# Paired-image input loads, start-up polynomial in the idle PSUM banks, and a reworked g projection with a bias-seeded accumulator

A Trainium2 kernel in Tile, reviewed for correctness before it was run.

## The reference

~~~python
import numpy as np
import jax
import jax.numpy as jnp
def _softmax(x, axis=-1):
    return jax.nn.softmax(x, axis=axis)
def _gelu(x):
    return jax.nn.gelu(x, approximate=True)
def _silu(x):
    return jax.nn.silu(x)
def _sigmoid(x):
    return jax.nn.sigmoid(x)
def _layernorm(x, axis=-1, eps=1e-5):
    m = jnp.mean(x, axis=axis, keepdims=True)
    v = jnp.var(x, axis=axis, keepdims=True)
    return (x - m) / jnp.sqrt(v + eps)
def _scatter_add(tgt, idx, src, axis=0):
    return tgt.at[idx].add(src)
def _segment_sum(src, seg, n):
    return jax.ops.segment_sum(src, seg, n)
kernel_name = 'mk_conv_seq_d2_conv_nchw64_685f7f'
def setup_inputs(seed: int = 0):
    np.random.seed(seed)
    _w = jnp.asarray
    def _rec_inputs():
        import jax
        import jax.numpy as jnp
        _gk = jax.random.key(seed)
        x = -0.0002023 + 1 * jax.random.normal(jax.random.fold_in(_gk, 1), (32, 64, 56, 56), jnp.float32)
        return x
    x = _rec_inputs()
    def _L0_conv_setup():
        import jax, jax.numpy as jnp
        import numpy as np
        G = 8
        CPG = 8
        C = G * CPG
        OC2 = CPG * (CPG + 1) // 2
        OC3 = CPG * (CPG + 1) * (CPG + 2) // 6
        CONV3_SCALE = 0.1
        _I2, _J2 = np.triu_indices(CPG)
        _T3 = np.array([(i, j, k) for i in range(CPG) for j in range(i, CPG) for k in range(j, CPG)], dtype=np.int32)
        _I3, _J3, _K3 = (_T3[:, 0], _T3[:, 1], _T3[:, 2])
        key = jax.random.key(seed)
        ks = jax.random.split(key, 5)
        B, H, W = (32, 56, 56)
        inp = jax.random.normal(ks[0], (B, C, H, W), dtype=jnp.float32)
        W2 = jax.random.normal(ks[1], (G, CPG, OC2), dtype=jnp.float32) * (1.0 / np.sqrt(OC2))
        b2 = jax.random.normal(ks[2], (C,), dtype=jnp.float32) * 0.01
        W3 = jax.random.normal(ks[3], (G, CPG, OC3), dtype=jnp.float32) * (1.0 / np.sqrt(OC3))
        b3 = jax.random.normal(ks[4], (C,), dtype=jnp.float32) * 0.01
        beta2 = jnp.ones((1, C, 1, 1), dtype=jnp.float32)
        beta3 = jnp.ones((1, C, 1, 1), dtype=jnp.float32)
        return {'inp': inp, 'W2': W2, 'b2': b2, 'W3': W3, 'b3': b3, 'beta2': beta2, 'beta3': beta3}
    _L0_conv_all = _L0_conv_setup()
    _L0_conv_in = {k: v for k, v in _L0_conv_all.items() if k in ('W2', 'b2', 'W3', 'b3', 'beta2', 'beta3', )}
    del _L0_conv_all
    def _L1_conv_setup():
        import jax, jax.numpy as jnp
        import numpy as np
        N, C, H, W = (8, 64, 56, 56)
        NL_C = 0.5
        EPS = 1e-05
        def _bn(x, gamma, beta, mean, var):
            inv = jax.lax.rsqrt(var + EPS)
            return (x - mean[:, None, None]) * (inv * gamma)[:, None, None] + beta[:, None, None]
        key = jax.random.key(seed)
        ks = jax.random.split(key, 11)
        l = jax.random.normal(ks[0], (N, C, H, W), jnp.float32)
        w_inside = jax.random.normal(ks[1], (C, C, 1, 1), jnp.float32) * 0.1
        gamma1 = jax.random.normal(ks[2], (C,), jnp.float32)
        beta1 = jax.random.normal(ks[3], (C,), jnp.float32)
        mean1 = jax.random.normal(ks[4], (C,), jnp.float32)
        var1 = jax.random.uniform(ks[5], (C,), jnp.float32, 0.5, 1.5)
        w_dw = jax.random.normal(ks[6], (C, 1, 3, 3), jnp.float32) * 0.1
        gamma2 = jax.random.normal(ks[7], (C,), jnp.float32)
        beta2 = jax.random.normal(ks[8], (C,), jnp.float32)
        mean2 = jax.random.normal(ks[9], (C,), jnp.float32)
        var2 = jax.random.uniform(ks[10], (C,), jnp.float32, 0.5, 1.5)
        return dict(l=l, w_inside=w_inside, gamma1=gamma1, beta1=beta1, mean1=mean1, var1=var1, w_dw=w_dw, gamma2=gamma2, beta2=beta2, mean2=mean2, var2=var2)
    _L1_conv_all = _L1_conv_setup()
    _L1_conv_in = {k: v for k, v in _L1_conv_all.items() if k in ('w_inside', 'gamma1', 'beta1', 'mean1', 'var1', 'w_dw', 'gamma2', 'beta2', 'mean2', 'var2', )}
    del _L1_conv_all
    return {
        "x": x,
        "L0_conv_W2": _L0_conv_in["W2"],
        "L0_conv_b2": _L0_conv_in["b2"],
        "L0_conv_W3": _L0_conv_in["W3"],
        "L0_conv_b3": _L0_conv_in["b3"],
        "L0_conv_beta2": _L0_conv_in["beta2"],
        "L0_conv_beta3": _L0_conv_in["beta3"],
        "L1_conv_w_inside": _L1_conv_in["w_inside"],
        "L1_conv_gamma1": _L1_conv_in["gamma1"],
        "L1_conv_beta1": _L1_conv_in["beta1"],
        "L1_conv_mean1": _L1_conv_in["mean1"],
        "L1_conv_var1": _L1_conv_in["var1"],
        "L1_conv_w_dw": _L1_conv_in["w_dw"],
        "L1_conv_gamma2": _L1_conv_in["gamma2"],
        "L1_conv_beta2": _L1_conv_in["beta2"],
        "L1_conv_mean2": _L1_conv_in["mean2"],
        "L1_conv_var2": _L1_conv_in["var2"],
    }
def reference(x, L0_conv_W2, L0_conv_b2, L0_conv_W3, L0_conv_b3, L0_conv_beta2, L0_conv_beta3, L1_conv_w_inside, L1_conv_gamma1, L1_conv_beta1, L1_conv_mean1, L1_conv_var1, L1_conv_w_dw, L1_conv_gamma2, L1_conv_beta2, L1_conv_mean2, L1_conv_var2):
    import jax
    import jax.numpy as jnp
    def _L0_conv_ref(inp, W2, b2, W3, b3, beta2, beta3):
        import jax, jax.numpy as jnp
        import numpy as np
        G = 8
        CPG = 8
        C = G * CPG
        OC2 = CPG * (CPG + 1) // 2
        OC3 = CPG * (CPG + 1) * (CPG + 2) // 6
        CONV3_SCALE = 0.1
        _I2, _J2 = np.triu_indices(CPG)
        _T3 = np.array([(i, j, k) for i in range(CPG) for j in range(i, CPG) for k in range(j, CPG)], dtype=np.int32)
        _I3, _J3, _K3 = (_T3[:, 0], _T3[:, 1], _T3[:, 2])
        B, Ch, H, Wd = inp.shape
        x = inp.reshape(B, G, CPG, H, Wd)
        p2 = x[:, :, _I2] * x[:, :, _J2]
        y2 = jnp.einsum('bgihw,goi->bgohw', p2, W2).reshape(B, Ch, H, Wd) + b2[None, :, None, None]
        p3 = x[:, :, _I3] * x[:, :, _J3] * x[:, :, _K3]
        y3 = jnp.einsum('bgihw,goi->bgohw', p3, W3).reshape(B, Ch, H, Wd) + b3[None, :, None, None]
        return inp + y2 * beta2 + y3 * beta3 * CONV3_SCALE
    def _L1_conv_ref(l, w_inside, gamma1, beta1, mean1, var1, w_dw, gamma2, beta2, mean2, var2):
        import jax, jax.numpy as jnp
        import numpy as np
        N, C, H, W = (8, 64, 56, 56)
        NL_C = 0.5
        EPS = 1e-05
        def _bn(x, gamma, beta, mean, var):
            inv = jax.lax.rsqrt(var + EPS)
            return (x - mean[:, None, None]) * (inv * gamma)[:, None, None] + beta[:, None, None]
        n, n_in, h, w = l.shape
        c_red = int(NL_C * n_in)
        g = jax.lax.conv_general_dilated(l, w_inside, (1, 1), 'VALID', dimension_numbers=('NCHW', 'OIHW', 'NCHW'))
        g = jnp.clip(_bn(g, gamma1, beta1, mean1, var1), 0.0, 6.0)
        theta = l[:, :c_red]
        f = jnp.einsum('niab,nicd->nabcd', theta, theta)
        f = jax.nn.softmax(f.reshape(n, h * w, h, w), axis=1)
        f = jax.nn.softmax(f.reshape(n, h * w, h * w), axis=2)
        f = f.reshape(n, h, w, h, w)
        out = jnp.einsum('nabcd,nicd->niab', f, g)
        out = out / h * w
        out = jax.lax.conv_general_dilated(out, w_dw, (1, 1), ((1, 1), (1, 1)), dimension_numbers=('NCHW', 'OIHW', 'NCHW'), feature_group_count=n_in)
        out = _bn(out, gamma2, beta2, mean2, var2)
        return out + l
    def _gn(v, G=32, eps=1e-5):
        B_, C_, H_, W_ = v.shape
        g = v.reshape(B_, G, C_ // G, H_, W_)
        m = jnp.mean(g, axis=(2, 3, 4), keepdims=True)
        s = jnp.var(g, axis=(2, 3, 4), keepdims=True)
        return ((g - m) / jnp.sqrt(s + eps)).reshape(v.shape)
    def _ln_c(v, eps=1e-6):
        m = jnp.mean(v, axis=1, keepdims=True)
        s = jnp.var(v, axis=1, keepdims=True)
        return (v - m) / jnp.sqrt(s + eps)
    def _ln_t(v, eps=1e-5):
        m = jnp.mean(v, axis=-1, keepdims=True)
        s = jnp.var(v, axis=-1, keepdims=True)
        return (v - m) / jnp.sqrt(s + eps)
    def _to_tokens(v):
        B_, C_, H_, W_ = v.shape
        return v.reshape(B_, C_, H_ * W_).transpose(0, 2, 1)
    def _from_tokens(t, like):
        B_, C_, H_, W_ = like.shape
        return t.transpose(0, 2, 1).reshape(B_, C_, H_, W_)
    x = _L0_conv_ref(x, L0_conv_W2, L0_conv_b2, L0_conv_W3, L0_conv_b3, L0_conv_beta2, L0_conv_beta3)
    x = _L1_conv_ref(x, L1_conv_w_inside, L1_conv_gamma1, L1_conv_beta1, L1_conv_mean1, L1_conv_var1, L1_conv_w_dw, L1_conv_gamma2, L1_conv_beta2, L1_conv_mean2, L1_conv_var2)
    return x
_drawn_inputs = setup_inputs
def setup_inputs(seed=0):
    import zlib
    import numpy as np
    out = dict(_drawn_inputs(seed))
    spreads = {'L0_conv_beta2': (1.0, 0.2), 'L0_conv_beta3': (1.0, 0.6)}
    factors = {'L0_conv_b2': 8.0,
     'L0_conv_b3': 54.061,
     'L1_conv_var1': 184.369,
     'L1_conv_w_inside': 13.028,
     'L1_conv_mean1': 8.694}
    for name, (base, spread) in spreads.items():
        noise = np.random.default_rng([zlib.crc32(name.encode()), seed]).standard_normal(out[name].shape)
        drawn = base * np.exp(spread * noise) if base else spread * noise
        out[name] = jnp.asarray(drawn.astype(out[name].dtype))
    for name, factor in factors.items():
        out[name] = (out[name] * factor).astype(out[name].dtype)
    return out
~~~

## The kernel before

This version passed the check below.

~~~python
from contextlib import ExitStack
import numpy as np
import concourse.bass as bass
import concourse.tile as tile
from concourse import mybir
from concourse._compat import with_exitstack
FP = mybir.dt.float32
AF = mybir.ActivationFunctionType
ALU = mybir.AluOpType
AX = mybir.AxisListType
PSUM = bass.MemoryType.PSUM
G = 8
CPG = 8
C = G * CPG
CRED = C // 2
H = W = 56
N = H * W
CH = 7 * W
NCH = N // CH
HALF = NCH // 2
QT = 128
NQ = N // QT
TAIL = N - NQ * QT
BANK = 512
QB = 32
QW = N // 4
NBL = -(-QW // QB)
CG = C + 1
PER = BANK // CG
NK = 3
AUX = (NBL - NK * PER) * CG
NPC = -(-N // (BANK - AUX))
PCH = -(-N // NPC)
PCS = [(p, min(PCH, N - p)) for p in range(0, N, PCH)]
NROT = 6
EXT = CPG + NROT - 1
GM = 3
EPS = 1e-5
CONV3_SCALE = 0.1
STEPS = [
    (0, [0, 2, 4, 5]),
    (1, [0, 2, 4, 1]),
    (2, [0, 2, 4, 5]),
    (3, [0, 2, 4, 1]),
    (4, []),
]
NSLOT = 4
NRND = 5
NPROD = sum(1 + len(bs) for _, bs in STEPS)
PERM = np.array([(h * 4 + gl) * CPG + i for h in range(2) for i in range(CPG) for gl in range(4)])
COLS = ["b2", "beta2_0", "b3", "beta3_0", "gamma2", "beta2", "mean2", "var2"]
ROWS = ["beta2_0", "beta3_0", "gamma1", "beta1", "mean1", "var1"]
@with_exitstack
def tile_poly_conv_attention(
    ctx: ExitStack,
    tc: tile.TileContext,
    x: bass.AP,
    wpoly: bass.AP,
    wi: bass.AP,
    wd: bass.AP,
    cols: bass.AP,
    rows: bass.AP,
    out: bass.AP,
):
    nc = tc.nc
    B = out.shape[0]
    NP = B // 2
    IT = 2 * NQ + 1
    before = {}
    def pin(i):
        i = getattr(i, "ins", i)
        if i.engine in before:
            tc.add_manual_dep(
                i,
                before[i.engine],
                mybir.DependencyInfo(mybir.DependencyClass.NoSync, mybir.DependencyReason.DATA),
                reason="order",
            )
        before[i.engine] = i.name
    class Pinned:
        def __init__(self, eng):
            self.eng = eng
        def __getattr__(self, op):
            f = getattr(self.eng, op)
            def call(*args, **kw):
                i = f(*args, **kw)
                pin(i)
                return i
            return call
    pe, dve, act, pool, sync = map(Pinned, (nc.tensor, nc.vector, nc.scalar, nc.gpsimd, nc.sync))
    const = ctx.enter_context(tc.tile_pool(name="const", bufs=1))
    xp = ctx.enter_context(tc.tile_pool(name="xp", bufs=2))
    prp = ctx.enter_context(tc.tile_pool(name="prp", bufs=8))
    yp = ctx.enter_context(tc.tile_pool(name="yp", bufs=1))
    thp = ctx.enter_context(tc.tile_pool(name="thp", bufs=1))
    ep = ctx.enter_context(tc.tile_pool(name="ep", bufs=5))
    rp = ctx.enter_context(tc.tile_pool(name="rp", bufs=1))
    sp = ctx.enter_context(tc.tile_pool(name="sp", bufs=5))
    ps = ctx.enter_context(tc.tile_pool(name="ps", bufs=1, space=PSUM))
    pa = ctx.enter_context(tc.tile_pool(name="pa", bufs=1, space=PSUM))
    px = ctx.enter_context(tc.tile_pool(name="px", bufs=1, space=PSUM))
    wq = const.tile([128, NRND, 2, 32], FP, name="wq")
    w4 = const.tile([128, 128], FP, name="w4")
    at = 0
    for s, (_, bs) in enumerate(STEPS):
        for h in range(2) if s < NSLOT else ():
            act.dma_start(
                out=wq[s::NSLOT, :, h, :],
                in_=wpoly[h * 32 : h * 32 + 32, at : at + NRND, h * 32 : h * 32 + 32],
            )
        if s == NSLOT:
            act.dma_start(out=w4, in_=wpoly[:, at, :])
        at += 1 + len(bs)
    colt = const.tile([128, len(COLS)], FP, name="colt")
    wdt = const.tile([128, 9], FP, name="wdt")
    wit = const.tile([128, C], FP, name="wit")
    rowt = const.tile([128, len(ROWS), C], FP, name="rowt")
    act.dma_start(out=rowt, in_=rows.partition_broadcast(128))
    for half in (0, C):
        act.dma_start(out=colt[half : half + C, :], in_=cols)
        act.dma_start(out=wdt[half : half + C, :], in_=wd)
        act.dma_start(out=wit[half : half + C, :], in_=wi)
    ax = px.tile([128, BANK], FP, name="ax")
    dve.memset(ax, 0.0)
    tt = const.tile([128, N], FP, name="tt")
    gq = const.tile([128, 2, NQ, 2, CG], FP, name="gq")
    gx = const.tile([128, 2, CG], FP, name="gx")
    pool.memset(gq[:, :, :, :, C:].rearrange("p a q j c -> p (a q j) c"), 1.0)
    pool.memset(gx[:, :, C:], 1.0)
    def col(name):
        return colt[:, COLS.index(name) : COLS.index(name) + 1]
    def row(name):
        return rowt[:, ROWS.index(name), :]
    def rsqrt_eps(name, var, n):
        v = const.tile([128, n], FP, name=f"v_{name}")
        dve.tensor_scalar(v, var, EPS, None, ALU.add)
        s = const.tile([128, n], FP, name=f"s_{name}")
        act.activation(s, v, AF.Sqrt)
        r = const.tile([128, n], FP, name=f"r_{name}")
        dve.reciprocal(r, s)
        h = const.tile([128, n], FP, name=f"h_{name}")
        dve.tensor_tensor(h, r, r, ALU.mult)
        dve.tensor_tensor(h, h, v, ALU.mult)
        dve.tensor_scalar(h, h, -0.5, 1.5, ALU.mult, ALU.add)
        dve.tensor_tensor(r, r, h, ALU.mult)
        return r
    b3row = const.tile([128, C], FP, name="b3row")
    dve.tensor_scalar(b3row, row("beta3_0"), CONV3_SCALE, None, ALU.mult)
    for k in range(NRND):
        by = row("beta2_0") if k == 0 else b3row
        w = wq[:, k, :, :].rearrange("p h o -> p (h o)")
        dve.tensor_tensor(w, w, by, ALU.mult)
    for half in (0, C):
        w = w4[:, half : half + C]
        dve.tensor_tensor(w, w, row("beta2_0"), ALU.mult)
    bias0 = const.tile([128, 1], FP, name="bias0")
    dve.tensor_tensor(bias0, col("b3"), col("beta3_0"), ALU.mult)
    dve.tensor_scalar(bias0, bias0, CONV3_SCALE, None, ALU.mult)
    t0 = const.tile([128, 1], FP, name="t0")
    dve.tensor_tensor(t0, col("b2"), col("beta2_0"), ALU.mult)
    dve.tensor_tensor(bias0, bias0, t0, ALU.add)
    s1 = rsqrt_eps("bn1", row("var1"), C)
    dve.tensor_tensor(s1, s1, row("gamma1"), ALU.mult)
    dve.tensor_tensor(wit, wit, s1, ALU.mult)
    bias1 = const.tile([128, C], FP, name="bias1")
    dve.tensor_tensor(bias1, row("mean1"), s1, ALU.mult)
    dve.tensor_tensor(bias1, row("beta1"), bias1, ALU.subtract)
    bias1r = const.tile([128, GM, C], FP, name="bias1r")
    for k in range(GM):
        dve.tensor_copy(bias1r[:, k, :], bias1)
    s2 = rsqrt_eps("bn2", col("var2"), 1)
    dve.tensor_tensor(s2, s2, col("gamma2"), ALU.mult)
    dve.tensor_scalar(wdt, wdt, s2, W / H, ALU.mult, ALU.mult)
    bias2 = const.tile([128, 1], FP, name="bias2")
    dve.tensor_tensor(bias2, col("mean2"), s2, ALU.mult)
    dve.tensor_tensor(bias2, col("beta2"), bias2, ALU.subtract)
    yt = yp.tile([128, 2, N], FP, name="y")
    ys = [yt[:, p, :] for p in range(2)]
    prods = {}
    NB = 8
    BR = H // NB
    stored = set()
    LOADS = {
        "0": [(0, 1, 0, 0)],
        "a": [(0, 1, 0, 1)],
        "2": [(0, 1, 2, 0)],
        "4": [(0, 1, 4, 0)],
        "b": [(0, 2, 5, 0), (1, 2, 1, 0)],
    }
    ROOM = {"q": 8, "pr": 17, "xc": 2}
    taken = dict.fromkeys(ROOM, 0)
    def products(n, c, ks, eng):
        p0, w = PCS[c]
        ident = f"{n}_{c}_{ks[0]}"
        def load(name, k):
            t = xp.tile(
                [128, PCH], FP, name=f"x{name}_{ident}_{k}",
                tag="x0" if name == "0" else "xs", bufs=5 if name == "0" else 8,
            )
            for s0, every, d, grow in LOADS[name]:
                src = bass.AP(
                    x.tensor,
                    ((4 * n + k) * EXT + d) * 4 * N + p0,
                    [[N, 32], [grow * 4 * N, NSLOT // every], [1, w]],
                )
                sync.dma_start(out=t[s0::every, :w] if every > 1 else t[:, :w], in_=src)
            return t[:, :w]
        x0 = {}
        rounds = [{}]
        both = []
        prods[n, c, ks] = rounds, both
        yield "q", len(ks)
        for k in ks:
            x0[k] = load("0", k)
            xa = load("a", k)
            q = prp.tile([128, PCH], FP, name=f"q_{ident}_{k}", tag="q", bufs=ROOM["q"])[:, :w]
            eng.tensor_tensor(q, x0[k], xa, ALU.mult)
            rounds[0][k] = q
        for r, of in enumerate(("0", "2", "4", "b")):
            rounds.append({})
            yield "pr", len(ks)
            for k in ks:
                xr = x0[k] if of == "0" else load(of, k)
                p = prp.tile([128, PCH], FP, name=f"p_{ident}_{k}_{r}", tag="pr", bufs=ROOM["pr"])[:, :w]
                eng.tensor_tensor(p, rounds[0][k], xr, ALU.mult)
                rounds[-1][k] = p
        at = slice(ks[0] * 32, ks[-1] * 32 + 32)
        yield "xc", 1
        yield "pr", 1
        for d in (0, 4):
            t = xp.tile([128, PCH], FP, name=f"xc{d}_{ident}", tag=f"xc{d}", bufs=ROOM["xc"])
            for k in ks:
                src = bass.AP(x.tensor, ((4 * n + k) * EXT + d) * 4 * N + p0, [[N, 32], [1, w]])
                sync.dma_start(out=t[k * 32 : k * 32 + 32, :w], in_=src)
            both.append(t[at, :w])
        p4 = prp.tile([128, PCH], FP, name=f"p4_{ident}", tag="pr", bufs=ROOM["pr"])[at, :w]
        eng.tensor_tensor(p4, both[0], both[1], ALU.mult)
        rounds.append({k: p4 for k in ks})
    feeds = []
    def advance():
        while feeds:
            gen, need = feeds[0]
            if need is None:
                need = next(gen, False)
                if need is False:
                    feeds.pop(0)
                    continue
            feeds[0] = gen, need
            tag, m = need
            if taken[tag] + m > ROOM[tag]:
                return
            taken[tag] += m
            feeds[0] = gen, None
    def feed(n, c, ks, eng):
        feeds.append((products(n, c, ks, eng), None))
    def clear():
        dve.memset(ax[:, AUX:], 0.0)
    def poly(n, c, ks, rs):
        p0, w = PCS[c]
        rounds = prods[n, c, ks][0]
        at = slice(ks[0] * 32, ks[-1] * 32 + 32)
        for r in rs:
            for k in ks:
                pe.matmul(
                    out=ax[k * 32 : k * 32 + 32, AUX : AUX + w],
                    lhsT=wq[:, r, k % 2, :] if r < NRND else w4[at, k * 32 : k * 32 + 32],
                    rhs=rounds[r][k],
                    start=False,
                    stop=(r == NRND),
                    skip_group_check=True,
                )
            taken["pr" if r else "q"] -= 1 if r == NRND else len(ks)
    def poly_out(n, c, ks):
        p0, w = PCS[c]
        at = slice(ks[0] * 32, ks[-1] * 32 + 32)
        assert all((n - 2, b) in stored for b in range(NB) if n > 1 and b * BR * W < p0 + w)
        xc = prods.pop((n, c, ks))[1][0]
        taken["xc"] -= 1
        dve.scalar_tensor_tensor(
            ys[n % 2][at, p0 : p0 + w], ax[at, AUX : AUX + w], bias0[at], xc, ALU.add, ALU.add
        )
    ths = {}
    def load_theta(b):
        y = ys[b // 2 % 2]
        p0 = (b % 2) * C
        th = thp.tile([128, N], FP, name=f"th_{b}", tag=f"th{b % 2}")
        for r in range(4):
            sync.dma_start(out=th[r * 32 : r * 32 + 32, :], in_=y[p0 : p0 + CRED, :])
        ths[b] = th
    def g_in(n, qs, j):
        y = ys[n % 2]
        kr = slice(j * C, j * C + C)
        for i, q in enumerate(qs):
            pr = slice(0, 128) if q < NQ else kr
            pe.matmul(
                out=ax[pr, AUX + i * C : AUX + i * C + C],
                lhsT=y[kr, q * QT : min(N, q * QT + QT)],
                rhs=wit[kr, :],
                start=False,
                stop=True,
                skip_group_check=True,
            )
    def g_out(n, qs, j):
        if qs[0] < NQ:
            m = len(qs)
            dst = gq[:, n % 2, qs[0] : qs[0] + m, j, :C]
            src = ax[:, AUX : AUX + m * C].rearrange("p (q c) -> p q c", c=C)
            by = bias1r[:, :m, :]
        else:
            at = slice(j * C, j * C + C)
            dst, src, by = gx[at, n % 2, :C], ax[at, AUX : AUX + C], bias1[at, :]
        dve.tensor_tensor(dst, src, by, ALU.add)
        dve.tensor_scalar(dst, dst, 0.0, 6.0, ALU.max, ALU.min)
    def tile_at(t):
        n, r = divmod(t, IT)
        return n, (0 if r < NQ else 2 if r == NQ else 1), r % (NQ + 1)
    es = {}
    stats = {}
    avs = {}
    def scores(t, half):
        n, kind, q = tile_at(t)
        if half == 0:
            es[t] = ep.tile([128, N], FP, name=f"e_{t}", tag="e")
            mx = sp.tile([128, 2], FP, name=f"mx_{t}", tag="mx")
            nm = sp.tile([128, 1], FP, name=f"nm_{t}", tag="nm")
            z = sp.tile([128, 1], FP, name=f"z_{t}", tag="z")
            rz = sp.tile([128, 1], FP, name=f"rz_{t}", tag="rz")
            stats[t] = mx, nm, z, rz
        p = ps.tile([128, HALF, BANK], FP, name=f"ps_{t}_{half}", tag="ps")
        for j in range(HALF):
            r = j * 32
            c = half * HALF + j
            for i in (0, 1) if kind == 2 else (kind,):
                th = ths[2 * n + i][r : r + CRED, :]
                o0, k0, m = (i * C, NQ * QT, TAIL) if kind == 2 else (0, q * QT, QT)
                pe.matmul(
                    out=p[o0 : o0 + m, j, :CH],
                    lhsT=th[:, k0 : k0 + m],
                    rhs=th[:, bass.ts(c, CH)],
                    start=True,
                    stop=True,
                )
        e = es[t][:, half * HALF * CH : (half + 1) * HALF * CH]
        dve.tensor_scalar(
            e.rearrange("p (j c) -> p j c", c=CH), p[:, :, :CH], 1.0, None, ALU.mult, ALU.max,
            accum_out=stats[t][0][:, half : half + 1],
        )
    def first_softmax(t):
        mx, nm, z, _ = stats[t]
        dve.tensor_reduce(nm, mx, AX.X, ALU.max, negate=True)
        act.activation(es[t], es[t], AF.Exp, bias=nm, scale=1.0, accum_out=z)
    def second_softmax(t):
        _, _, z, rz = stats.pop(t)
        dve.reciprocal(rz, z)
        act.activation(es[t], es[t], AF.Exp, scale=rz)
    def block(av, i):
        if i < NK * PER:
            return av[:, i // PER, i % PER * CG : (i % PER + 1) * CG]
        return ax[:, (i - NK * PER) * CG : (i - NK * PER + 1) * CG]
    def attend(t, b, part):
        n, kind, q = tile_at(t)
        e = es[t]
        rows_ = slice((b % 2) * C, (b % 2) * C + C) if kind == 2 else slice(0, 128)
        g = gx[rows_, n % 2, :] if kind == 2 else gq[:, n % 2, q, kind, :]
        first = kind == b % 2 == 0 and q == 0 or kind == 2 and b % 2 == 1
        last = kind == 2 and b % 2 == 0 or kind == b % 2 == 1 and q == NQ - 1
        if first and part == 0:
            avs[b] = pa.tile([128, NK, BANK], FP, name=f"av_{b}", tag="av")
        for i in range(0, 2 * PER) if part == 0 else range(2 * PER, NBL):
            o = block(avs[b], i)
            for j in range(4):
                q0 = j * QW + min(i * QB, QW - QB)
                pe.matmul(
                    out=o[j * 32 : j * 32 + 32, :],
                    lhsT=e[rows_, q0 : q0 + QB],
                    rhs=g,
                    start=first and i < NK * PER and i % PER == 0,
                    stop=last,
                    skip_group_check=True,
                )
    nums = {}
    def take(b, k):
        if k == 0:
            nums[b] = rp.tile([128, 2, NBL, QB], FP, name=f"num_{b}", tag="num")
        i0, i1 = k * PER, min(NBL, (k + 1) * PER)
        src = avs[b][:, k, :] if k < NK else ax
        src = src[:, : (i1 - i0) * CG].rearrange("p (i c) -> p i c", c=CG)
        rd = sp.tile([128, PER, 1], FP, name=f"rd_{b}_{k}", tag="rd")[:, : i1 - i0, :]
        dve.reciprocal(rd, src[:, :, C:])
        dve.tensor_tensor(
            nums[b][:, :, i0:i1, :],
            src[:, :, :C].rearrange("p i (h c) -> p h i c", h=2),
            rd.unsqueeze(1).to_broadcast([128, 2, i1 - i0, QB]),
            ALU.mult,
        )
        if k == NK:
            dve.memset(ax[:, :AUX], 0.0)
            del avs[b]
    def turn(b, h):
        if h == 0:
            tr = rp.tile([128, 2, QW], FP, name=f"tr_{b}", tag="tr")
            nums[b] = nums[b], tr
        num, tr = nums[b]
        dve.transpose(
            tr[:, h, : QW - QW % QB], num[:, h, : NBL - 1, :].rearrange("p i c -> p (i c)")
        )
        dve.transpose(tr[:, h, QW - QB :], num[:, h, NBL - 1, :])
    def place(b):
        _, tr = nums.pop(b)
        for h in range(2):
            o0 = (b % 2) * C + h * 32
            for j in range(4):
                sync.dma_start(
                    out=tt[o0 : o0 + 32, bass.ts(j, QW)], in_=tr[j * 32 : j * 32 + 32, h, :]
                )
    TAPS = [(4, 1, 1)] + [(k, *divmod(k, 3)) for k in range(9) if k != 4]
    def conv_step(n, i):
        b, i = divmod(i, 9)
        k, dy, dx = TAPS[i]
        y = ys[n % 2]
        blk = y[:, bass.ts(b, BR * W)]
        if i == 0:
            dve.tensor_scalar(blk, blk, bias2, None, ALU.add)
        r0, r1 = max(b * BR, 1 - dy), min(b * BR + BR, H + 1 - dy)
        x0, x1 = max(0, 1 - dx), min(W, W + 1 - dx)
        yr = y.rearrange("p (r w) -> p r w", w=W)[:, r0:r1, x0:x1]
        tr = tt.rearrange("p (r w) -> p r w", w=W)
        dve.scalar_tensor_tensor(
            yr,
            tr[:, r0 + dy - 1 : r1 + dy - 1, x0 + dx - 1 : x1 + dx - 1],
            wdt[:, k : k + 1],
            yr,
            ALU.mult,
            ALU.add,
        )
        if i == 8:
            stored.add((n, b))
            sync.dma_start(
                out=out[2 * n : 2 * n + 2].rearrange("b c n -> (b c) n")[:, bass.ts(b, BR * W)],
                in_=blk,
            )
    beside = {}
    def put(t, at, what):
        beside.setdefault((t, at), []).append(what)
    def run(t, at):
        for f in beside.pop((t, at), []):
            f()
    LAG = 3
    ALL, ONE, TWO = (0, 1, 2, 3), (0, 1), (2, 3)
    last = NP * IT
    def unit(hs, todo, out_):
        def go():
            todo()
            if out_ is not None:
                out_()
                clear()
        put(hs // 2, f"aux{hs % 2}", go)
    def poly_unit(n, c, ks, slots):
        per = (NRND + 1) // len(slots)
        for i, hs in enumerate(slots):
            rs = range(i * per, i * per + per)
            unit(
                hs,
                lambda rs=rs: poly(n, c, ks, rs),
                (lambda: poly_out(n, c, ks)) if i == len(slots) - 1 else None,
            )
    def g_unit(n, qs, j, hs):
        unit(hs, lambda: g_in(n, qs, j), lambda: g_out(n, qs, j))
    GS = [list(range(q, min(q + GM, NQ))) for q in range(0, NQ, GM)] + [[NQ]]
    def ready(qs):
        end = min(N, (qs[-1] + 1) * QT)
        return next(c for c, (p, w) in enumerate(PCS) if p + w >= end)
    put(-1, "aux0", lambda: [feed(0, c, ONE, dve) for c in range(NPC)])
    for c in range(NPC):
        for r in range(NRND + 1):
            put(-1, "aux0", advance)
            put(-1, "aux0", lambda c=c, r=r: poly(0, c, ONE, [r]))
        put(-1, "aux0", advance)
        put(-1, "aux0", lambda c=c: poly_out(0, c, ONE))
        put(-1, "aux0", clear)
        if c == NPC - 1:
            put(-1, "aux0", lambda: load_theta(0))
        for qs in GS:
            if ready(qs) == c:
                g_unit(0, qs, 0, -2)
    put(0, "feed", lambda: [feed(0, c, TWO, pool) for c in range(NPC)])
    for c in range(NPC):
        poly_unit(0, c, TWO, [2 * c + 2, 2 * c + 3])
    put(NPC + 1, "loads", lambda: load_theta(1))
    for i, qs in enumerate(GS):
        g_unit(0, qs, 1, 2 * NPC + 2 + i)
    for n in range(NP):
        base = n * IT
        if n:
            put(base + 2, "loads", lambda n=n: load_theta(2 * n + 1))
        if n + 1 < NP:
            todo = []
            for c in range(NPC):
                todo += [(c, i) for i in range(3)]
                todo += [(qs, j) for qs in GS for j in range(2) if ready(qs) == c]
            hs0 = 2 * base + (2 * NPC + 2 + len(GS) if n == 0 else 20)
            hs1 = 2 * (base + IT) - 3
            at = [hs0 + i * (hs1 - hs0) // (len(todo) - 1) for i in range(len(todo))]
            slots = {}
            for what, hs in zip(todo, at):
                if isinstance(what[0], int):
                    slots.setdefault(what[0], []).append(hs)
            for what, hs in zip(todo, at):
                if isinstance(what[0], list):
                    g_unit(n + 1, *what, hs)
                elif what[1] == 0:
                    poly_unit(n + 1, what[0], ALL, slots[what[0]])
            put(slots[NPC - 1][-1] // 2 + 1, "loads", lambda n=n: load_theta(2 * n + 2))
            put(
                base + (NPC if n == 0 else 3), "feed",
                lambda n=n: [feed(n + 1, c, ALL, pool) for c in range(NPC)],
            )
        for b, end in ((2 * n, base + NQ), (2 * n + 1, base + IT - 1)):
            t = end + LAG
            put(t + 2, "gap0", lambda b=b: turn(b, 0))
            put(t + 2, "gap1", lambda b=b: turn(b, 1))
            put(t + 3 if b % 2 else base + 43, "loads", lambda b=b: place(b))
        t = base + IT + LAG + 4
        for i in range(9 * NB):
            k = i // 3 if i < 27 else 9 + (i - 27) // 2
            put(t + k, "gap1" if (i % 3 == 2 if i < 27 else i % 2 == 0) else "gap0",
                lambda n=n, i=i: conv_step(n, i))
    run(-1, "aux0")
    t = 0
    while t < last + LAG or beside:
        u = t - LAG
        new, old = t < last, 0 <= u < last
        todo = []
        if old:
            n, kind, q = tile_at(u)
            todo = [2 * n, 2 * n + 1] if kind == 2 else [2 * n + kind]
        run(t, "loads")
        run(t, "feed")
        advance()
        if new:
            scores(t, 0)
        run(t, "gap0")
        if old:
            attend(u, todo[0], 0)
        run(t, "aux0")
        if new:
            scores(t, 1)
            first_softmax(t)
        if 0 <= t - 1 < last:
            second_softmax(t - 1)
        run(t, "gap1")
        if old:
            attend(u, todo[0], 1)
        run(t, "aux1")
        if old and (kind == 2 or kind == 1 and q == NQ - 1):
            for k in range(NK + 1):
                if kind == 2 or k < 2:
                    take(todo[0], k)
                else:
                    put(t + 1, "gap0", lambda b=todo[0], k=k: take(b, k))
        if len(todo) == 2:
            attend(u, todo[1], 0)
            attend(u, todo[1], 1)
        if old:
            del es[u]
        t += 1
def _poly_weights(w2, w3):
    i2, j2 = np.triu_indices(CPG)
    at2 = {ij: k for k, ij in enumerate(zip(i2.tolist(), j2.tolist()))}
    t3 = [(i, j, k) for i in range(CPG) for j in range(i, CPG) for k in range(j, CPG)]
    at3 = {ijk: k for k, ijk in enumerate(t3)}
    wts = np.zeros((2, 2, CPG, 4, NPROD, 2, 2, CPG, 4), np.float32)
    seen = set()
    p = 0
    def place(w, at, p, offsets):
        for i in range(CPG):
            m = tuple(sorted((i + o) % CPG for o in offsets))
            if m in seen:
                continue
            seen.add(m)
            for img in range(2):
                for g in range(G):
                    h, gl = divmod(g, 4)
                    wts[img, h, i, gl, p, img, h, :, gl] = w[g, :, at[m]]
    for a, bs in STEPS:
        place(w2, at2, p, (0, a))
        for k, b in enumerate(bs):
            place(w3, at3, p + 1 + k, (0, a, b))
        p += 1 + len(bs)
    assert len(seen) == len(at2) + len(at3)
    return wts.reshape(128, NPROD, 128)
def kernel(**inputs):
    import concourse.bacc as _bacc
    from concourse.bass_utils import run_bass_kernel_spmd as _run
    a = {k: np.asarray(v) for k, v in inputs.items()}
    B = a["x"].shape[0]
    xg = a["x"].reshape(B, 2, 4, CPG, N).transpose(0, 1, 3, 2, 4)
    xg = np.concatenate([xg, xg[:, :, : EXT - CPG]], axis=2).reshape(B, 2, EXT * 4, N)
    vec = {
        "b2": a["L0_conv_b2"],
        "b3": a["L0_conv_b3"],
        "beta2_0": a["L0_conv_beta2"].reshape(C),
        "beta3_0": a["L0_conv_beta3"].reshape(C),
        **{k: a[f"L1_conv_{k}"] for k in ("gamma1", "beta1", "mean1", "var1")},
        **{k: a[f"L1_conv_{k}"] for k in ("gamma2", "beta2", "mean2", "var2")},
    }
    vec = {k: v[PERM] for k, v in vec.items()}
    arrays = {
        "x": xg,
        "wpoly": _poly_weights(a["L0_conv_W2"], a["L0_conv_W3"]),
        "wi": a["L1_conv_w_inside"].reshape(C, C)[PERM][:, PERM].T,
        "wd": a["L1_conv_w_dw"].reshape(C, 9)[PERM],
        "cols": np.stack([vec[k] for k in COLS], axis=1),
        "rows": np.stack([vec[k] for k in ROWS], axis=0),
    }
    arrays = {f"in_{k}_dram": np.ascontiguousarray(v) for k, v in arrays.items()}
    nc = _bacc.Bacc("TRN2", target_bir_lowering=False, num_devices=1)
    args = [
        nc.dram_tensor(k, v.shape, mybir.dt.from_np(v.dtype), kind="ExternalInput").ap()
        for k, v in arrays.items()
    ]
    args.append(nc.dram_tensor("out_0_dram", (B, C, N), FP, kind="ExternalOutput").ap())
    with tile.TileContext(nc) as tc:
        tile_poly_conv_attention(tc, *args)
    r = _run(nc, [arrays], core_ids=[0])
    got = r.results[0]["out_0_dram"]
    res = np.empty_like(got)
    res[:, PERM] = got
    return res.reshape(B, C, H, W)
~~~

## The change

The change halves the number of input DMAs by fetching two image halves per transfer. It moves the start-up polynomial from the shared `ax` bank into the seven PSUM banks that are idle before attention begins, so successive chunks overlap. The g projection becomes 32-column matmuls over all 128 partitions, with `wit` zero-padded so that each image sees only its own weights. The bias is placed in the accumulator beforehand, so `g_out` needs only the clip.

~~~diff
--- before.py
+++ after.py
@@ -112,15 +112,16 @@
             act.dma_start(out=w4, in_=wpoly[:, at, :])
         at += 1 + len(bs)
     colt = const.tile([128, len(COLS)], FP, name="colt")
     wdt = const.tile([128, 9], FP, name="wdt")
-    wit = const.tile([128, C], FP, name="wit")
+    wit = const.tile([128, 2, C], FP, name="wit")
+    dve.memset(wit, 0.0)
     rowt = const.tile([128, len(ROWS), C], FP, name="rowt")
     act.dma_start(out=rowt, in_=rows.partition_broadcast(128))
     for half in (0, C):
         act.dma_start(out=colt[half : half + C, :], in_=cols)
         act.dma_start(out=wdt[half : half + C, :], in_=wd)
-        act.dma_start(out=wit[half : half + C, :], in_=wi)
+        act.dma_start(out=wit[half : half + C, half // C, :], in_=wi)
     ax = px.tile([128, BANK], FP, name="ax")
     dve.memset(ax, 0.0)
     tt = const.tile([128, N], FP, name="tt")
     gq = const.tile([128, 2, NQ, 2, CG], FP, name="gq")
@@ -160,9 +161,10 @@
     dve.tensor_tensor(t0, col("b2"), col("beta2_0"), ALU.mult)
     dve.tensor_tensor(bias0, bias0, t0, ALU.add)
     s1 = rsqrt_eps("bn1", row("var1"), C)
     dve.tensor_tensor(s1, s1, row("gamma1"), ALU.mult)
-    dve.tensor_tensor(wit, wit, s1, ALU.mult)
+    for j in range(2):
+        dve.tensor_tensor(wit[:, j, :], wit[:, j, :], s1, ALU.mult)
     bias1 = const.tile([128, C], FP, name="bias1")
     dve.tensor_tensor(bias1, row("mean1"), s1, ALU.mult)
     dve.tensor_tensor(bias1, row("beta1"), bias1, ALU.subtract)
     bias1r = const.tile([128, GM, C], FP, name="bias1r")
@@ -186,54 +188,60 @@
         "2": [(0, 1, 2, 0)],
         "4": [(0, 1, 4, 0)],
         "b": [(0, 2, 5, 0), (1, 2, 1, 0)],
     }
-    ROOM = {"q": 8, "pr": 17, "xc": 2}
+    ROOM = {"q": 8, "pr": 15, "xc": 2}
+    XB = {"x0": 3, "xs": 5}
     taken = dict.fromkeys(ROOM, 0)
     def products(n, c, ks, eng):
         p0, w = PCS[c]
         ident = f"{n}_{c}_{ks[0]}"
         def load(name, k):
             t = xp.tile(
-                [128, PCH], FP, name=f"x{name}_{ident}_{k}",
-                tag="x0" if name == "0" else "xs", bufs=5 if name == "0" else 8,
+                [128, 2, PCH], FP, name=f"x{name}_{ident}_{k}",
+                tag="x0" if name == "0" else "xs", bufs=XB["x0" if name == "0" else "xs"],
             )
             for s0, every, d, grow in LOADS[name]:
                 src = bass.AP(
                     x.tensor,
                     ((4 * n + k) * EXT + d) * 4 * N + p0,
-                    [[N, 32], [grow * 4 * N, NSLOT // every], [1, w]],
+                    [[N, 32], [grow * 4 * N, NSLOT // every], [EXT * 4 * N, 2], [1, w]],
                 )
-                sync.dma_start(out=t[s0::every, :w] if every > 1 else t[:, :w], in_=src)
-            return t[:, :w]
+                sync.dma_start(out=t[s0::every, :, :w] if every > 1 else t[:, :, :w], in_=src)
+            return [t[:, i, :w] for i in range(2)]
         x0 = {}
         rounds = [{}]
         both = []
         prods[n, c, ks] = rounds, both
         yield "q", len(ks)
-        for k in ks:
-            x0[k] = load("0", k)
-            xa = load("a", k)
-            q = prp.tile([128, PCH], FP, name=f"q_{ident}_{k}", tag="q", bufs=ROOM["q"])[:, :w]
-            eng.tensor_tensor(q, x0[k], xa, ALU.mult)
-            rounds[0][k] = q
+        for k in ks[::2]:
+            x0[k], x0[k + 1] = load("0", k)
+            for i, xa in enumerate(load("a", k), k):
+                q = prp.tile([128, PCH], FP, name=f"q_{ident}_{i}", tag="q", bufs=ROOM["q"])[:, :w]
+                eng.tensor_tensor(q, x0[i], xa, ALU.mult)
+                rounds[0][i] = q
         for r, of in enumerate(("0", "2", "4", "b")):
             rounds.append({})
             yield "pr", len(ks)
-            for k in ks:
-                xr = x0[k] if of == "0" else load(of, k)
-                p = prp.tile([128, PCH], FP, name=f"p_{ident}_{k}_{r}", tag="pr", bufs=ROOM["pr"])[:, :w]
-                eng.tensor_tensor(p, rounds[0][k], xr, ALU.mult)
-                rounds[-1][k] = p
+            for k in ks[::2]:
+                xr = [x0[k], x0[k + 1]] if of == "0" else load(of, k)
+                for i in (k, k + 1):
+                    p = prp.tile([128, PCH], FP, name=f"p_{ident}_{i}_{r}", tag="pr", bufs=ROOM["pr"])[:, :w]
+                    eng.tensor_tensor(p, rounds[0][i], xr[i - k], ALU.mult)
+                    rounds[-1][i] = p
         at = slice(ks[0] * 32, ks[-1] * 32 + 32)
         yield "xc", 1
         yield "pr", 1
-        for d in (0, 4):
-            t = xp.tile([128, PCH], FP, name=f"xc{d}_{ident}", tag=f"xc{d}", bufs=ROOM["xc"])
-            for k in ks:
-                src = bass.AP(x.tensor, ((4 * n + k) * EXT + d) * 4 * N + p0, [[N, 32], [1, w]])
-                sync.dma_start(out=t[k * 32 : k * 32 + 32, :w], in_=src)
-            both.append(t[at, :w])
+        t = xp.tile([128, 2, PCH], FP, name=f"xc_{ident}", tag="xc", bufs=ROOM["xc"])
+        for k in ks[::2]:
+            for d in range(2):
+                src = bass.AP(
+                    x.tensor,
+                    ((4 * n + k) * EXT + 4 * d) * 4 * N + p0,
+                    [[EXT * 4 * N, 2], [N, 32], [1, w]],
+                )
+                sync.dma_start(out=t[k * 32 : k * 32 + 64, d, :w], in_=src)
+        both += [t[at, 0, :w], t[at, 1, :w]]
         p4 = prp.tile([128, PCH], FP, name=f"p4_{ident}", tag="pr", bufs=ROOM["pr"])[at, :w]
         eng.tensor_tensor(p4, both[0], both[1], ALU.mult)
         rounds.append({k: p4 for k in ks})
     feeds = []
@@ -252,33 +260,44 @@
             taken[tag] += m
             feeds[0] = gen, None
     def feed(n, c, ks, eng):
         feeds.append((products(n, c, ks, eng), None))
-    def clear():
-        dve.memset(ax[:, AUX:], 0.0)
-    def poly(n, c, ks, rs):
+    FOR_POLY, FOR_G = range(2)
+    def prepare(what):
+        if what == FOR_POLY:
+            dve.memset(ax[:, AUX:], 0.0)
+        if what == FOR_G:
+            dve.tensor_copy(
+                ax[:, AUX : AUX + GM * C].rearrange("p (q c) -> p q c", c=C), bias1r
+            )
+    def poly(n, c, ks, rs, acc=None):
         p0, w = PCS[c]
         rounds = prods[n, c, ks][0]
+        own = acc is not None
+        if not own:
+            acc = ax[:, AUX:]
         at = slice(ks[0] * 32, ks[-1] * 32 + 32)
         for r in rs:
             for k in ks:
                 pe.matmul(
-                    out=ax[k * 32 : k * 32 + 32, AUX : AUX + w],
+                    out=acc[k * 32 : k * 32 + 32, :w],
                     lhsT=wq[:, r, k % 2, :] if r < NRND else w4[at, k * 32 : k * 32 + 32],
                     rhs=rounds[r][k],
-                    start=False,
+                    start=own and r == 0,
                     stop=(r == NRND),
                     skip_group_check=True,
                 )
             taken["pr" if r else "q"] -= 1 if r == NRND else len(ks)
-    def poly_out(n, c, ks):
+    def poly_out(n, c, ks, acc=None):
+        if acc is None:
+            acc = ax[:, AUX:]
         p0, w = PCS[c]
         at = slice(ks[0] * 32, ks[-1] * 32 + 32)
         assert all((n - 2, b) in stored for b in range(NB) if n > 1 and b * BR * W < p0 + w)
         xc = prods.pop((n, c, ks))[1][0]
         taken["xc"] -= 1
         dve.scalar_tensor_tensor(
-            ys[n % 2][at, p0 : p0 + w], ax[at, AUX : AUX + w], bias0[at], xc, ALU.add, ALU.add
+            ys[n % 2][at, p0 : p0 + w], acc[at, :w], bias0[at], xc, ALU.add, ALU.add
         )
     ths = {}
     def load_theta(b):
         y = ys[b // 2 % 2]
@@ -288,30 +307,28 @@
             sync.dma_start(out=th[r * 32 : r * 32 + 32, :], in_=y[p0 : p0 + CRED, :])
         ths[b] = th
     def g_in(n, qs, j):
         y = ys[n % 2]
-        kr = slice(j * C, j * C + C)
         for i, q in enumerate(qs):
-            pr = slice(0, 128) if q < NQ else kr
-            pe.matmul(
-                out=ax[pr, AUX + i * C : AUX + i * C + C],
-                lhsT=y[kr, q * QT : min(N, q * QT + QT)],
-                rhs=wit[kr, :],
-                start=False,
-                stop=True,
-                skip_group_check=True,
-            )
+            for k in range(4) if q < NQ else (2 * j, 2 * j + 1):
+                p0 = q * QT + (k if q < NQ else k - 2 * j) * 32
+                pe.matmul(
+                    out=ax[k * 32 : k * 32 + 32, AUX + i * C : AUX + i * C + C],
+                    lhsT=y[:, p0 : p0 + 32],
+                    rhs=wit[:, j, :],
+                    start=False,
+                    stop=True,
+                    skip_group_check=True,
+                )
     def g_out(n, qs, j):
         if qs[0] < NQ:
             m = len(qs)
             dst = gq[:, n % 2, qs[0] : qs[0] + m, j, :C]
             src = ax[:, AUX : AUX + m * C].rearrange("p (q c) -> p q c", c=C)
-            by = bias1r[:, :m, :]
         else:
             at = slice(j * C, j * C + C)
-            dst, src, by = gx[at, n % 2, :C], ax[at, AUX : AUX + C], bias1[at, :]
-        dve.tensor_tensor(dst, src, by, ALU.add)
-        dve.tensor_scalar(dst, dst, 0.0, 6.0, ALU.max, ALU.min)
+            dst, src = gx[at, n % 2, :C], ax[at, AUX : AUX + C]
+        dve.tensor_scalar(dst, src, 0.0, 6.0, ALU.max, ALU.min)
     def tile_at(t):
         n, r = divmod(t, IT)
         return n, (0 if r < NQ else 2 if r == NQ else 1), r % (NQ + 1)
     es = {}
@@ -447,43 +464,68 @@
             f()
     LAG = 3
     ALL, ONE, TWO = (0, 1, 2, 3), (0, 1), (2, 3)
     last = NP * IT
-    def unit(hs, todo, out_):
-        def go():
-            todo()
-            if out_ is not None:
-                out_()
-                clear()
-        put(hs // 2, f"aux{hs % 2}", go)
+    units = []
+    def unit(hs, what, todo, out_):
+        units.append((hs, what, todo, out_))
+    def place_units():
+        units.sort(key=lambda u: u[0])
+        for i, (hs, what, todo, out_) in enumerate(units):
+            then = units[i + 1][1] if i + 1 < len(units) else None
+            def go(todo=todo, out_=out_, then=then):
+                todo()
+                if out_ is not None:
+                    out_()
+                    prepare(then)
+            put(hs // 2, f"aux{hs % 2}", go)
     def poly_unit(n, c, ks, slots):
         per = (NRND + 1) // len(slots)
         for i, hs in enumerate(slots):
             rs = range(i * per, i * per + per)
             unit(
                 hs,
+                FOR_POLY,
                 lambda rs=rs: poly(n, c, ks, rs),
                 (lambda: poly_out(n, c, ks)) if i == len(slots) - 1 else None,
             )
     def g_unit(n, qs, j, hs):
-        unit(hs, lambda: g_in(n, qs, j), lambda: g_out(n, qs, j))
+        unit(hs, FOR_G, lambda: g_in(n, qs, j), lambda: g_out(n, qs, j))
     GS = [list(range(q, min(q + GM, NQ))) for q in range(0, NQ, GM)] + [[NQ]]
     def ready(qs):
         end = min(N, (qs[-1] + 1) * QT)
         return next(c for c, (p, w) in enumerate(PCS) if p + w >= end)
     put(-1, "aux0", lambda: [feed(0, c, ONE, dve) for c in range(NPC)])
-    for c in range(NPC):
+    put(-1, "aux0", lambda: prepare(FOR_G))
+    banks = {}
+    def bank(c):
+        k, r = divmod(c, HALF + NK)
+        if r == 0:
+            t = ps.tile([128, HALF, BANK], FP, name=f"pp_{k}", tag="ps")
+            banks.update({k * (HALF + NK) + i: t[:, i, :] for i in range(HALF)})
+        if r == HALF:
+            t = pa.tile([128, NK, BANK], FP, name=f"pq_{k}", tag="av")
+            banks.update({k * (HALF + NK) + HALF + i: t[:, i, :] for i in range(NK)})
+        return banks[c]
+    def first_poly(c):
+        acc = bank(c)
         for r in range(NRND + 1):
-            put(-1, "aux0", advance)
-            put(-1, "aux0", lambda c=c, r=r: poly(0, c, ONE, [r]))
-        put(-1, "aux0", advance)
-        put(-1, "aux0", lambda c=c: poly_out(0, c, ONE))
-        put(-1, "aux0", clear)
-        if c == NPC - 1:
-            put(-1, "aux0", lambda: load_theta(0))
+            advance()
+            poly(0, c, ONE, [r], acc)
+        advance()
+        poly_out(0, c, ONE, acc)
+    def first_g(c):
         for qs in GS:
             if ready(qs) == c:
-                g_unit(0, qs, 0, -2)
+                g_in(0, qs, 0)
+                g_out(0, qs, 0)
+                prepare(FOR_G if qs[0] < NQ else FOR_POLY)
+    for c in range(NPC):
+        put(-1, "aux0", lambda c=c: first_poly(c))
+        if c:
+            put(-1, "aux0", lambda c=c: first_g(c - 1))
+    put(-1, "aux0", lambda: load_theta(0))
+    put(-1, "aux0", lambda: first_g(NPC - 1))
     put(0, "feed", lambda: [feed(0, c, TWO, pool) for c in range(NPC)])
     for c in range(NPC):
         poly_unit(0, c, TWO, [2 * c + 2, 2 * c + 3])
     put(NPC + 1, "loads", lambda: load_theta(1))
@@ -524,8 +566,9 @@
         for i in range(9 * NB):
             k = i // 3 if i < 27 else 9 + (i - 27) // 2
             put(t + k, "gap1" if (i % 3 == 2 if i < 27 else i % 2 == 0) else "gap0",
                 lambda n=n, i=i: conv_step(n, i))
+    place_units()
     run(-1, "aux0")
     t = 0
     while t < last + LAG or beside:
         u = t - LAG
~~~

## The check

The check is the build for the chip, then a run in the instruction-level simulator with its race detector on. The run must end, and the outputs must be finite and agree with the reference within bounds. The ways it can end:

A. it passes
B. a data race: two accesses to the same memory (SBUF, PSUM or DRAM) that nothing orders, a PSUM bank conflict among them
C. a semaphore race: a wait that different increments can meet, or an increment or clear that is not ordered with a wait and can change what the wait sees
D. deadlock or hang: instructions wait on each other for ever, whether the build finds the cycle, the simulator stops, or the run times out
E. NaN or inf turns up in an output or on the way
F. wrong values: finite, but they differ from the reference by more than the check allows
G. a read of memory that was never written or still holds another tile's data, or an access out of bounds
H. the build refuses the kernel: no space, an operand or instruction that the hardware rules do not allow, or a check of the builder such as low-precision accumulation
I. the chip stops the program with an error

## The review, before the run

**Least trusted: `g_in` at start-up.** It used to read `y[kr, ...]`, the 64 partitions of image `j`. It now reads `lhsT=y[:, p0 : p0 + 32]`, all 128 partitions, and relies on the zero half of `wit[:, j, :]` to cancel the other image.

That needs the other half of `y` to be finite. `yt = yp.tile([128, 2, N], FP, name="y")` has no memset. Its only writers are `poly_out` and, much later, `conv_step`.

Before the main loop, `first_poly(c)` calls `poly_out(0, c, ONE, acc)` with `ONE = (0, 1)`, so `at` is `slice(0, 64)`. `first_g(c)` then calls `g_in(0, qs, 0)`. Partitions 64..127 of `ys[0]` are first written by the `TWO` units, at half-steps 2..27, after the whole start-up.

All 25 g tiles of image 0 therefore contract over 64 rows of never-written SBUF, which the simulator holds as NaN. NaN times 0 is NaN, so all of `ax[:, AUX:AUX+192]` becomes NaN. The clip in `g_out` then reads it. No dependency can help, because no earlier write exists. Later pairs are safe: `ALL` writes all 128 partitions before their g units, and image 1's g units run after both halves exist.

**Bias seed.** `prepare(FOR_G)` copies `bias1r` into `ax` with the VectorE, and the matmuls use `start=False`. The Trainium skill's "PSUM — Partial Sum Buffer" says VectorE writes do not change the written bits, so only a zero seed is safe in either bit state. The start-up polynomial no longer touches `ax`, so the first g unit is the bank's first matmul. If the bits begin clear, that unit (tiles 0..2) loses its bias. Later units find the bits set, since nothing in `ax` uses `start=True`. This is a second fault, hidden behind the NaN.

**SBUF space.** With PCH = 242, a single tile is 968 bytes and a pair is 1936. Rounded to 32 bytes, the pools total about 212,288 bytes per partition before and 213,216 after. 208 KiB is 212,992. Unrounded, the new total is about 211,700. A build refusal is a real possibility if the rounding and the limit are exactly these.

**DMA shapes.** `load` now has a four-dimensional source, `[N,32],[..],[EXT*4*N,2],[1,w]`, against a `[128, 2, w]` destination. The element order agrees: row, slot, image half, column. Whether the builder accepts four dimensions is a smaller build risk. The `xc` loads have three, and 64 partitions match `[2, 32]`.

**Rooms and slots.**
- `pr` falls to 15 while a full `ALL` chunk needs 17. Rounds 1..3 take 12, and round 4 waits for `poly` of round 1. The first and third sub-units are at least two half-steps apart, so an `advance` falls between them.
- `TWO` needs 9 per chunk, which fits.
- An `ALL` chunk holds two `x0` tiles, within the 3 slots. `xs` tiles are consumed at once. `xc` stays counted against 2.

**Start-up banks.** Chunks 0..3 use `pp_0`, 4..6 `pq_0`, 7..10 `pp_1` and 11..12 `pq_1`. Each reuse follows the last `poly_out` of its predecessor in program order. `start=own and r == 0` clears only that chunk's bank and quadrants. No cycle found.

**Preparation order.** Units are sorted by half-step, and spacing is at least one. `then` names the next unit's kind, and the start-up ends with `FOR_POLY` before the first `TWO` unit. Safe.

**Other checks.**
- Tail indexing in `g_in` puts tokens 3072..3135 in partitions `j*64..j*64+63`, as `g_out` expects.
- The `wit` memset overlaps its DMAs, so they are ordered. Scaling both planes by `s1` keeps the zeros.
- Same-bank PE and VectorE accesses to `ax` go through tracked tiles.

The NaN is certain once the kernel builds. The doubt is whether the build refuses first, or whether the fault is reported as an unwritten read.

A 0.02, B 0.02, C 0.01, D 0.03, E 0.49, F 0.06, G 0.16, H 0.20, I 0.01

Forecast: E

## The result

The version was refused by the build.

~~~text
ValueError: Not enough space for pool "sp" with 0.78125 kb per partition, max_allocated=0 in MemoryType.SB. There was 0.40625 kb per partition left
  Pool allocated at kernel.py:98
  line 667, in kernel: tile_poly_conv_attention(tc, *args)
~~~

## The repair

A later version passed the same check. Against the failing version:

~~~diff
--- before.py
+++ after.py
@@ -93,7 +93,7 @@
     prp = ctx.enter_context(tc.tile_pool(name="prp", bufs=8))
     yp = ctx.enter_context(tc.tile_pool(name="yp", bufs=1))
     thp = ctx.enter_context(tc.tile_pool(name="thp", bufs=1))
-    ep = ctx.enter_context(tc.tile_pool(name="ep", bufs=5))
+    ep = ctx.enter_context(tc.tile_pool(name="ep", bufs=4))
     rp = ctx.enter_context(tc.tile_pool(name="rp", bufs=1))
     sp = ctx.enter_context(tc.tile_pool(name="sp", bufs=5))
     ps = ctx.enter_context(tc.tile_pool(name="ps", bufs=1, space=PSUM))
@@ -122,6 +122,15 @@
         act.dma_start(out=wdt[half : half + C, :], in_=wd)
         act.dma_start(out=wit[half : half + C, half // C, :], in_=wi)
     ax = px.tile([128, BANK], FP, name="ax")
+    for k in range(2):
+        pe.matmul(
+            out=ax[:, k * 256 : k * 256 + 256],
+            lhsT=w4,
+            rhs=wq.rearrange("p k h o -> p (k h o)")[:, :256],
+            start=(k == 0),
+            stop=True,
+            skip_group_check=True,
+        )
     dve.memset(ax, 0.0)
     tt = const.tile([128, N], FP, name="tt")
     gq = const.tile([128, 2, NQ, 2, CG], FP, name="gq")
@@ -178,6 +187,7 @@
     dve.tensor_tensor(bias2, col("beta2"), bias2, ALU.subtract)
     yt = yp.tile([128, 2, N], FP, name="y")
     ys = [yt[:, p, :] for p in range(2)]
+    pool.memset(ys[0][C:, :], 0.0)
     prods = {}
     NB = 8
     BR = H // NB
@@ -189,57 +199,54 @@
         "4": [(0, 1, 4, 0)],
         "b": [(0, 2, 5, 0), (1, 2, 1, 0)],
     }
-    ROOM = {"q": 8, "pr": 15, "xc": 2}
-    XB = {"x0": 3, "xs": 5}
+    ROOM = {"q": 8, "pr": 20, "xc": 2}
     taken = dict.fromkeys(ROOM, 0)
     def products(n, c, ks, eng):
         p0, w = PCS[c]
         ident = f"{n}_{c}_{ks[0]}"
         def load(name, k):
             t = xp.tile(
-                [128, 2, PCH], FP, name=f"x{name}_{ident}_{k}",
-                tag="x0" if name == "0" else "xs", bufs=XB["x0" if name == "0" else "xs"],
+                [128, PCH], FP, name=f"x{name}_{ident}_{k}",
+                tag="x0" if name == "0" else "xs", bufs=7 if name == "0" else 13,
             )
             for s0, every, d, grow in LOADS[name]:
                 src = bass.AP(
                     x.tensor,
                     ((4 * n + k) * EXT + d) * 4 * N + p0,
-                    [[N, 32], [grow * 4 * N, NSLOT // every], [EXT * 4 * N, 2], [1, w]],
+                    [[N, 32], [grow * 4 * N, NSLOT // every], [1, w]],
                 )
-                sync.dma_start(out=t[s0::every, :, :w] if every > 1 else t[:, :, :w], in_=src)
-            return [t[:, i, :w] for i in range(2)]
+                sync.dma_start(out=t[s0::every, :w] if every > 1 else t[:, :w], in_=src)
+            return t[:, :w]
         x0 = {}
         rounds = [{}]
         both = []
         prods[n, c, ks] = rounds, both
         yield "q", len(ks)
-        for k in ks[::2]:
-            x0[k], x0[k + 1] = load("0", k)
-            for i, xa in enumerate(load("a", k), k):
-                q = prp.tile([128, PCH], FP, name=f"q_{ident}_{i}", tag="q", bufs=ROOM["q"])[:, :w]
-                eng.tensor_tensor(q, x0[i], xa, ALU.mult)
-                rounds[0][i] = q
+        for k in ks:
+            x0[k] = load("0", k)
+            xa = load("a", k)
+            q = prp.tile([128, PCH], FP, name=f"q_{ident}_{k}", tag="q", bufs=ROOM["q"])[:, :w]
+            eng.tensor_tensor(q, x0[k], xa, ALU.mult)
+            rounds[0][k] = q
         for r, of in enumerate(("0", "2", "4", "b")):
             rounds.append({})
             yield "pr", len(ks)
-            for k in ks[::2]:
-                xr = [x0[k], x0[k + 1]] if of == "0" else load(of, k)
-                for i in (k, k + 1):
-                    p = prp.tile([128, PCH], FP, name=f"p_{ident}_{i}_{r}", tag="pr", bufs=ROOM["pr"])[:, :w]
-                    eng.tensor_tensor(p, rounds[0][i], xr[i - k], ALU.mult)
-                    rounds[-1][i] = p
+            for k in ks:
+                xr = x0[k] if of == "0" else load(of, k)
+                p = prp.tile([128, PCH], FP, name=f"p_{ident}_{k}_{r}", tag="pr", bufs=ROOM["pr"])[:, :w]
+                eng.tensor_tensor(p, rounds[0][k], xr, ALU.mult)
+                rounds[-1][k] = p
         at = slice(ks[0] * 32, ks[-1] * 32 + 32)
         yield "xc", 1
         yield "pr", 1
         t = xp.tile([128, 2, PCH], FP, name=f"xc_{ident}", tag="xc", bufs=ROOM["xc"])
-        for k in ks[::2]:
-            for d in range(2):
-                src = bass.AP(
-                    x.tensor,
-                    ((4 * n + k) * EXT + 4 * d) * 4 * N + p0,
-                    [[EXT * 4 * N, 2], [N, 32], [1, w]],
-                )
-                sync.dma_start(out=t[k * 32 : k * 32 + 64, d, :w], in_=src)
+        for d in range(2):
+            src = bass.AP(
+                x.tensor,
+                ((4 * n + ks[0]) * EXT + 4 * d) * 4 * N + p0,
+                [[EXT * 4 * N, len(ks)], [N, 32], [1, w]],
+            )
+            sync.dma_start(out=t[at, d, :w], in_=src)
         both += [t[at, 0, :w], t[at, 1, :w]]
         p4 = prp.tile([128, PCH], FP, name=f"p4_{ident}", tag="pr", bufs=ROOM["pr"])[at, :w]
         eng.tensor_tensor(p4, both[0], both[1], ALU.mult)
~~~

## Which parts matter

Each of these was run through the same check:

- the repair without its part at lines 192 to 193 (from `ROOM = {"q": 8, "pr": 15, "xc": 2}`) of the failing version: passed the check
- only the part of the repair at lines 96 to 96 (from `ep = ctx.enter_context(tc.tile_pool(name="ep", bufs=5))`) of the failing version: was refused by the build ("ValueError: Unable to balance aps with more than 3 dims for APs x0_0_0_0_0_173 and in_x_dram with shapes [128, 2, 1, 242] and [32, 4, 2, 242]; aps [[484, 128], [242, 2], [1, 1], [1, 242]] and [[3136, 32], [0, 4], [163072, 2], [1, 242]] /   Generated at kernel.py:86 /   line 666, in kernel: with tile.TileContext(nc) as tc:")
- only the part of the repair at lines 200 to 210 (from `[128, 2, PCH], FP, name=f"x{name}_{ident}_{k}",`) of the failing version: was refused by the build ("ValueError: too many values to unpack (expected 2) /   line 523, in <lambda>: put(-1, "aux0", lambda c=c: first_poly(c)) /   line 512, in first_poly: advance()")
- the repair without its part at lines 96 to 96 (from `ep = ctx.enter_context(tc.tile_pool(name="ep", bufs=5))`) of the failing version: was refused by the build ("ValueError: Not enough space for pool "rp" with 12.375 kb per partition, max_allocated=0 in MemoryType.SB. There was 3.8125 kb per partition left /   Pool allocated at kernel.py:97 /   line 674, in kernel: tile_poly_conv_attention(tc, *args)")
- the repair without its part at lines 125 to 181 (from `dve.memset(ax, 0.0)`) of the failing version: read memory that it had not written, or went out of bounds ("RuntimeError: Attempt to read data for sbuf tensor y_170 (id: 29) accessed memory that's partially uninitialized")
- the repair without its part at lines 216 to 221 (from `for k in ks[::2]:`) of the failing version: was refused by the build ("ValueError: too many values to unpack (expected 2) /   line 530, in <lambda>: put(-1, "aux0", lambda c=c: first_poly(c)) /   line 519, in first_poly: advance()")

## Why

**The fault.** The SBUF pools together ask for more bytes per partition than the builder has. It places the pools in code order, and `sp` is the last SBUF pool, so `sp` is the one named. Its five tags (`mx`, `nm`, `z`, `rz`, `rd`), five slots each and 32 bytes a slot, make 800 bytes. That is the message's 0.78125 kb, and it confirms rounding to 32 bytes.

With N = 3136 and PCH = 242, the failing version needs, in bytes per partition:

- `const`: 44,512
- `xp`: (3 + 5 + 2) × 1952 = 19,520
- `prp`: (8 + 15) × 992 = 22,816
- `yp`: 25,088
- `thp`: 25,088
- `ep`: 5 × 12,544 = 62,720
- `rp`: 12,672

This is 212,416 before `sp`. The message leaves 0.40625 kb, or 416 bytes, so the limit is 212,832. `sp` needs 800 and falls 384 short.

The earlier version needed 212,288 in all and had 544 bytes spare. The change adds 928:

- `wit = const.tile([128, 2, C], FP, name="wit")` adds 256.
- The paired tiles under `XB = {"x0": 3, "xs": 5}`, with the paired `xc` tile, add 2,656.
- `ROOM = {"q": 8, "pr": 15, "xc": 2}` gives back only 1,984.

**What removes it.** `ep = ctx.enter_context(tc.tile_pool(name="ep", bufs=4))` frees 12,544 bytes. Run alone, it gets past the space check. The rest of the repair without it is refused at `rp`, with 3.8125 kb (3,904 bytes) left, which gives the same limit of 212,832. This is a real cure: with `LAG = 3` the loop holds the score tiles of at most four trips, t to t-3, and the complete repair passes with four slots.

**Faults behind it.** With only `ep` cut, the build stops on the first paired load: "Unable to balance aps with more than 3 dims". The source is `[[3136, 32], [0, 4], [163072, 2], [1, 242]]`, where 163072 is `EXT * 4 * N`, the step from one image half to the next, added to `load`. The repair returns to one image half per load, which is three dimensions. The hunks that make `load` return one tile and that loop over `for k in ks:` belong together: the run with the `load` hunk alone and the run of the repair without the hunk of the `q` loop both fail with "too many values to unpack (expected 2)".

The repair without its part at lines 125 to 181 builds, then stops on an unwritten read of `y_170`. At start-up `poly_out` has written only partitions 0 to 63, while `g_in` reads all 128. `pool.memset(ys[0][C:, :], 0.0)` supplies the missing half, and the zero half of `wit` cancels it.

**Not needed for a pass.** The `ROOM` line and the removal of `XB`: the repair without them passed, so a `pr` room of 15 is enough there. The rewritten `xc` loads were not run on their own.

**Not settled.** The two priming matmuls into `ax` were removed only together with the `y` memset, so no run shows whether the bias seed needs them. The seed concern rests on the Trainium skill's "PSUM — Partial Sum Buffer", which says VectorE writes leave the written bits alone. A smaller space cure, one `pr` slot less (992 bytes), would clear the 384-byte shortfall by this count; not run, and it would not touch the later faults.

## On a chip

No program is produced, so nothing reaches a chip, but the limit stands for real memory. The Trainium skill's "SBUF — State Buffer" gives about 208 KiB (212,992 bytes) usable per partition on trn2 after the DMA-descriptor scratch, and the 213,216 bytes asked for exceed that too.

## The review in hindsight

The review had the deciding number and passed over it: "Rounded to 32 bytes, the pools total about 212,288 bytes per partition before and 213,216 after. 208 KiB is 212,992." Both totals are exact, and the second is over the limit.

It then retreated to "A build refusal is a real possibility if the rounding and the limit are exactly these" and gave H 0.20. The overshoot of 224 bytes should have decided: the count and the figure it was held against were both in hand, and a space refusal comes before any simulated read.

"Whether the builder accepts four dimensions is a smaller build risk" was also underweighted, being the next refusal once space was freed. Two separate build risks shared one small chance.

The start-up read of unwritten `y` in `g_in` was correctly found. But it was forecast as NaN (E), and "The NaN is certain once the kernel builds" was wrong: the run without that part of the repair stops at the read itself, which is G. The view that the rooms of 15 suffice was borne out by the run that kept them.

## What to carry to other kernels

When a change widens tiles or adds slots, add up the SBUF pools open together per partition with each slot rounded to 32 bytes, and compare with the limit before studying run-time faults. If the padded sum of the pools open together is over the builder's limit, the build refuses the kernel before any simulated read. Count the dimensions of each new DMA access pattern as well, since here an added axis over image halves made a transfer the builder could not balance. A zero weight does not excuse reading an operand half that was never written: the simulator stops at the read.
